# A change to a kernel

A Trainium2 kernel in raw Bass. Each change is traced through the code before it is run; then its result is given, and at the end why.

## The inputs

From the reference program:

~~~python
kernel_name = 'mk_pixart_resid_d2_seqx_r8_7ea5da'
~~~

The reference program's inputs, by name, type and shape:

~~~text
x: float32 [2, 512, 128]
cond_1024: float32 [2, 128]
ctx_1024: float32 [2, 77, 128]
mask_BxS_bf0: bool [2, 512]
mask_BxS2_bf0: bool [2, 77]
L0_xcond_attn1_wq: float32 [128, 1024]
L0_xcond_attn1_wk: float32 [128, 1024]
L0_xcond_attn1_wv: float32 [128, 1024]
L0_xcond_attn1_wo: float32 [1024, 128]
L0_xcond_attn1_bo: float32 [128]
L0_xcond_attn2_wq: float32 [128, 1024]
L0_xcond_attn2_wk: float32 [128, 1024]
L0_xcond_attn2_wv: float32 [128, 1024]
L0_xcond_attn2_wo: float32 [1024, 128]
L0_xcond_attn2_bo: float32 [128]
L0_xcond_ff_w1: float32 [128, 1024]
L0_xcond_ff_b1: float32 [1024]
L0_xcond_ff_w2: float32 [512, 128]
L0_xcond_ff_b2: float32 [128]
L0_xcond_norm1_w: float32 [128, 256]
L0_xcond_norm1_b: float32 [256]
L0_xcond_norm2_w: float32 [128, 256]
L0_xcond_norm2_b: float32 [256]
L0_xcond_norm3_w: float32 [128, 256]
L0_xcond_norm3_b: float32 [256]
L0_ffn_positions: int32 [128]
L0_ffn_theta: float32 [32]
L0_ffn_gamma1: float32 [128]
L0_ffn_gamma2: float32 [128]
L0_ffn_q_w: float32 [128, 1024]
L0_ffn_q_b: float32 [1024]
L0_ffn_k_w: float32 [128, 1024]
L0_ffn_k_b: float32 [1024]
L0_ffn_v_w: float32 [128, 1024]
L0_ffn_v_b: float32 [1024]
L0_ffn_o_w: float32 [1024, 128]
L0_ffn_o_b: float32 [128]
L0_ffn_router_w: float32 [128, 31]
L0_ffn_router_b: float32 [31]
L0_ffn_sh_w1: float32 [128, 128]
L0_ffn_sh_b1: float32 [128]
L0_ffn_sh_w2: float32 [128, 128]
L0_ffn_sh_b2: float32 [128]
L0_ffn_re_w1: float32 [31, 128, 128]
L0_ffn_re_b1: float32 [31, 128]
L0_ffn_re_w2: float32 [31, 128, 128]
L0_ffn_re_b2: float32 [31, 128]
L1_xcond_n1_w: float32 [6, 256, 128]
L1_xcond_n1_b: float32 [6, 256]
L1_xcond_n2_w: float32 [6, 256, 128]
L1_xcond_n2_b: float32 [6, 256]
L1_xcond_n3_w: float32 [6, 256, 128]
L1_xcond_n3_b: float32 [6, 256]
L1_xcond_qkv_w: float32 [6, 384, 128]
L1_xcond_so_w: float32 [6, 128, 128]
L1_xcond_cq_w: float32 [6, 128, 128]
L1_xcond_ck_w: float32 [6, 128, 128]
L1_xcond_cv_w: float32 [6, 128, 128]
L1_xcond_co_w: float32 [6, 128, 128]
L1_xcond_f1_w: float32 [6, 512, 128]
L1_xcond_f1_b: float32 [6, 512]
L1_xcond_f2_w: float32 [6, 128, 512]
L1_xcond_f2_b: float32 [6, 128]
L1_ffn_gate_w: float32 [64, 128]
L1_ffn_gate_bias: float32 [64]
L1_ffn_We_gate: float32 [64, 128, 64]
L1_ffn_We_up: float32 [64, 128, 64]
L1_ffn_We_down: float32 [64, 64, 128]
L1_ffn_Ws_gate: float32 [128, 64]
L1_ffn_Ws_up: float32 [128, 64]
L1_ffn_Ws_down: float32 [64, 128]
~~~

## The kernel

This version passes the check below. Parts that the changes do not touch are left out, as marked.

~~~python
from contextlib import ExitStack
import numpy as np
import concourse.bass as bass
from concourse import mybir
ALU = mybir.AluOpType
ACT = mybir.ActivationFunctionType
AX = mybir.AxisListType
F32 = mybir.dt.float32
BF16 = mybir.dt.bfloat16
I32 = mybir.dt.int32
U8 = mybir.dt.uint8
P = 128
B = 2
S = 512
TB = S // P
T = B * TB
CTX = 77
H = 16
DH = 64
PAIRS = H // 2
LAYERS = 6
HD = 8
# ... lines 23 to 35 left out
PAIR_D = E_D // 2
class Chain:
    def __init__(self, eng, sem):
        self.eng, self.sem, self.base, self.n = eng, sem, 0, 0
# ... lines 40 to 43 left out
    def after(self, ins):
        self.step(ins)
        self.eng.wait_ge(self.sem, self.base + self.n)
# ... lines 47 to 97 left out
    for bank in banks:
        last = pe.matmul(m.ps[:, bank, :], lhsT=m.zero[:, 0:P], rhs=m.zero[:], start=False, stop=True)
# ... lines 100 to 102 left out
def build(nc, a, debug=None):
    ctx = ExitStack()
    with ctx:
# ... lines 106 to 108 left out
        def sem(name):
            taken.append(nc.alloc_semaphore(name=name))
            return taken[-1]
# ... lines 112 to 116 left out
        m.sb, m.sem = sb, sem
# ... lines 118 to 120 left out
        m.hT = sb("hT", [P, B, S])
# ... lines 122 to 127 left out
        m.ident = sb("ident", [P, P])
        m.identb = sb("identb", [P, P], BF16)
        m.zero = sb("zero", [1, S], BF16)
        m.condT = sb("condT", [P, B])
        m.ctxT = sb("ctxT", [P, B, CTX])
# ... lines 133 to 135 left out
        m.ps = ctx.enter_context(nc.psum_tensor("ps", [P, 8, 512], F32))
        m.big = sb("big", [P, E_MOE * EW])
        m.pair = sb("pair", [P, 4 * S])
        m.cn = sb("cn", [P, T * P])
# ... lines 140 to 179 left out
        last = pe.matmul(emb[:, k, :], lhsT=normw[:, k * P:(k + 1) * P], rhs=m.condT[:], start=True, stop=True)
    last.then_inc(done, 1)
class Opening:
# ... lines 183 to 216 left out
        for one in (m.ident, m.identb):
# ... lines 218 to 237 left out
    def copy(self, act, b, bank):
        act.wait_ge(self.outer[b].turned, 1)
        self.outer[b].copy(act, bank).then_inc(self.outer[b].hT_ready, 1)
# ... lines 241 to 254 left out
    def angles(self, dve, part):
        TWO_PI = 6.283185307179586
        C1 = 6.28125
        C2 = float(np.uint32(np.float32(TWO_PI - C1).view(np.uint32) & 0xFFFFF000).view(np.float32))
# ... lines 259 to 299 left out
def norm_block(nc, m, name, k=None, first=None, add_row=None, rms_row=None, to_y=False,
               first_only=False, loads=None, later=None):
    order = m.sem(name + "_order")
    xn_ready, turned, hT_ready = m.sem(name + "_xn"), m.sem(name + "_turned"), m.sem(name + "_hT")
    emb_done, tables = m.sem(name + "_emb"), m.sem(name + "_tables")
    with nc.Block() as block:
# ... lines 306 to 308 left out
        def _(dve):
# ... lines 310 to 313 left out
            source = m.x if first_only else m.y
# ... lines 315 to 334 left out
        def _(act):
# ... lines 336 to 343 left out
            for b in range(B):
# ... lines 345 to 347 left out
                else:
                    act.activation(m.hT[:, b, :], m.ps[:, b, :], ACT.Identity, bias=m.aff[:, k, 1, b:b + 1],
                                   scale=m.aff[:, k, 0, b:b + 1]).then_inc(hT_ready, 1)
class Norm:
# ... lines 352 to 354 left out
        self.order, self.xn_ready, self.turned, self.hT_ready = \
# ... lines 356 to 366 left out
    def root(self, dve, part):
        m, c = self.m, self.c
        if part == 0:
            seed_steps(c, dve, m, TB, self.rms_row is not None)
        else:
            y, t, u, v = m.rs[:, 0:TB], m.lnt[:, 0:TB], m.lnu[:, 0:TB], m.lnv[:, 0:TB]
            c.after(dve.tensor_tensor(t, y, y, ALU.mult))
            c.after(dve.scalar_tensor_tensor(u, t, -0.5, v, ALU.mult, ALU.mult))
            c.after(dve.scalar_tensor_tensor(y, u, 1.5, y, ALU.add, ALU.mult))
# ... lines 376 to 390 left out
    def turn(self, pe, out):
        m, b = self.m, self.b
        pe.wait_ge(self.xn_ready, 1)
        for t in range(TB):
            last = pe.transpose(out[:, t * P:(t + 1) * P], m.xn[:, b * TB + t, :], m.ident[:])
        return last
    def copy(self, act, source):
        m, b, k = self.m, self.b, self.k
        if k is None:
            return act.activation(m.hT[:, b, :], source, ACT.Copy)
        return act.activation(m.hT[:, b, :], source, ACT.Identity, bias=m.aff[:, k, 1, b:b + 1],
                              scale=m.aff[:, k, 0, b:b + 1])
def self_attention_block(nc, m, name, w, w_loaded, rope=None, bias=None, tail=None, opening=None):
    causal = rope is not None
    sem = lambda s: m.sem(f"{name}_{s}")
    roped, q_ready, k_ready = sem("roped"), sem("q_ready"), sem("k_ready")
    s_done, max_done, exp_done, inverted, p_ready = \
        (sem(s) for s in ("s_done", "max_done", "exp_done", "inverted", "p_ready"))
    pv_done, cT_ready = sem("pv_done"), sem("cT_ready")
    ring = Mem()
    ring.filled = {bank: sem(f"filled{bank}") for bank in (4, 5, 7)}
    ring.emptied = {bank: sem(f"emptied{bank}") for bank in (4, 5, 7)}
    filled, emptied, place = ring.filled, ring.emptied, {}
    WQ, WK, WV, WO, WQR, WKR = (P * i for i in range(6))
    N = B * PAIRS
    STEPS = N * TB
    SCALE = 0.125
    S_BANK, PV_BANK, RING = 0, 6, (4, 5, 7)
    keys = lambda t: (t + 1) * P if causal else S
    first_q = lambda kt: kt * P if causal else 0
    half = lambda h: slice(DH * h, DH * (h + 1))
    ps = m.ps
# ... lines 423 to 425 left out
    def turned(i):
# ... lines 427 to 430 left out
    def arrived(eng, key):
        bank, use = place[key]
        eng.wait_ge(filled[bank], use)
        return bank
    def drained(eng, key):
        bank, use = place[key]
        eng.wait_ge(emptied[bank], use)
    ring.arrived, ring.drained = arrived, drained
    with nc.sbuf_tensor(name + "_q", [P, 3, S], F32) as qT, \
            nc.sbuf_tensor(name + "_k", [P, 3, S], F32) as kT, \
            nc.sbuf_tensor(name + "_rot", [P, 2, 2, S], F32) as rot, \
            nc.sbuf_tensor(name + "_v", [P, 4, TB, P], F32) as v, \
            nc.sbuf_tensor(name + "_nm", [P, 2, 2], F32) as nm, \
            nc.sbuf_tensor(name + "_sums", [P, 2, 2], F32) as sums, \
            nc.sbuf_tensor(name + "_inv", [P, 2, 2], F32) as inv, \
            nc.sbuf_tensor(name + "_p", [P, 2, 2, S], F32) as prob, \
            nc.sbuf_tensor(name + "_pT", [P, 2, TB, 2, S], F32) as probT, \
            nc.sbuf_tensor(name + "_cT", [P, 2, S], F32) as cT, nc.Block() as block:
# ... lines 449 to 466 left out
        def _(pe):
            hT = lambda n: m.hT[:, n // PAIRS, :]
            weight = lambda n, col: w[:, n % PAIRS, col:col + P]
            uses, turns, begun = dict.fromkeys(RING, 0), [], []
            def fill(key):
                bank = RING[len(turns) % len(RING)]
                turns.append(key)
                uses[bank] += 1
                place[key] = bank, uses[bank]
                if uses[bank] > 1:
                    pe.wait_ge(emptied[bank], uses[bank] - 1)
                return bank
# ... lines 479 to 515 left out
            def turn(i):
# ... lines 517 to 577 left out
        def _(act):
# ... lines 579 to 584 left out
            def exps(i):
                n, t = divmod(i, TB)
                act.wait_ge(max_done, i + 1)
                if i >= 2:
                    for key, _ in turned(i - 2):
                        arrived(act, key)
                for h in range(2):
                    act.activation(prob[:, i % 2, h, 0:keys(t)], ps[:, S_BANK + 2 * (i % 2) + h, 0:keys(t)], ACT.Exp,
                                   bias=nm[:, i % 2, h:h + 1], accum_out=sums[:, i % 2, h:h + 1]).then_inc(exp_done, 1)
            def copy_turned(i):
                n, t = divmod(i, TB)
                if t == 0 and n >= 2:
                    act.wait_ge(pv_done, (n - 1) * TB)
# ... lines 598 to 603 left out
            def copy_context(n):
                act.wait_ge(pv_done, (n + 1) * TB)
# ... lines 606 to 612 left out
                ins.then_inc(cT_ready, 1)
# ... lines 614 to 619 left out
            for i in range(STEPS):
# ... lines 621 to 628 left out
                if opening is not None and (n, t) == (PAIRS - 4, 3):
                    bank = arrived(act, "turn_norm")
                    opening.outer[1].copy(act, ps[:, bank, :]).then_inc(emptied[bank], 1)
# ... lines 632 to 636 left out
        def _(dve):
# ... lines 638 to 640 left out
            def copy_qk(n, i):
                bank = arrived(dve, ("qk"[i], n))
                if n >= 3:
                    dve.wait_ge(s_done, (n - 2) * TB)
# ... lines 645 to 649 left out
            def rotate(n, i, r):
                bank = arrived(dve, (pieces[2 * i + r], n))
                if n and r == 0:
                    dve.wait_ge((q_ready, k_ready)[i], n)
# ... lines 654 to 657 left out
            def take(n, what):
                if rope is None:
                    copy_qk(n, "qk".index(what))
                else:
                    rotate(n, *divmod(pieces.index(what), 2))
            def row_max(i):
                n, t = divmod(i, TB)
                first = S_BANK + 2 * (i % 2)
                dve.wait_ge(s_done, i + 1)
                dve.tensor_reduce(nm[:, i % 2, :], ps[:, first:first + 2, 0:keys(t)], AX.X, ALU.max, negate=True)\
                    .then_inc(max_done, 1)
            def weights(i):
                n, t = divmod(i, TB)
                dve.wait_ge(exp_done, 2 * (i + 1))
                c.after(dve.reciprocal(inv[:, i % 2, :], sums[:, i % 2, :]))
                for h in range(2):
                    row = prob[:, i % 2, h, 0:keys(t)]
                    dve.tensor_scalar(row, row, inv[:, i % 2, h:h + 1], None, ALU.mult).then_inc(p_ready, 1)
            def add_out(n):
                bank = arrived(dve, ("out", n))
                if n % PAIRS:
                    drained(dve, ("out", n - 1))
                b = n // PAIRS
                y = m.y[:, b * TB:(b + 1) * TB, :]
                dve.tensor_tensor(y, y, ps[:, bank, :].rearrange("p (t d) -> p t d", t=TB), ALU.add)\
                    .then_inc(emptied[bank], 1)
            for what in pieces:
                take(0, what)
            row_max(0)
            row_max(1)
            weights(0)
            for what in pieces:
                take(1, what)
            for i in range(STEPS):
                n, t = divmod(i, TB)
                if n + 2 < N and t in (1, 2):
                    for what in at_step[t - 1]:
                        take(n + 2, what)
                if i + 2 < STEPS:
                    row_max(i + 2)
                if i + 1 < STEPS:
                    weights(i + 1)
                if t == 0 and n >= 3:
                    add_out(n - 3)
                    if n - 3 == PAIRS - 1 and tail is not None:
                        drained(dve, ("out", PAIRS - 1))
                if opening is not None:
                    if (n, t) == (4, 2):
                        drained(dve, ("out", 1))
                    opening.later(dve, n, t)
                if tail is not None:
                    tail.vector(dve, n, t, ring)
            for n in range(N - 3, N):
# ... lines 711 to 965 stand in the diff
        sp.dma_start(w[:, p0:p1, :], source[:, p0:p1, :]).then_inc(loaded, 16)
def stage_a(nc, a, m):
    w1_loaded = [m.sem(f"A1_w_loaded{i}") for i in range(3)]
    w2_loaded = [m.sem(f"A2_w_loaded{i}") for i in range(3)]
    later_loaded = m.sem("later_loaded")
    C4 = 4
    sem = lambda s: m.sem("A3_" + s)
    loaded, g_done, a_done, gelu_done, u_ready, f_done, y_added = \
        (sem(s) for s in ("loaded", "g_done", "a_done", "gelu_done", "u_ready", "f_done", "y_added"))
    norm2 = [Norm(m, f"A2n{b}", b, k=1, add_row=R_BO2) for b in range(B)]
    norm3 = [Norm(m, f"A3n{b}", b, k=2, add_row=R_FB2) for b in range(B)]
    with nc.sbuf_tensor("A_out", [P, S], F32) as out, nc.sbuf_tensor("A3_w1", [P, 8 * P], F32) as w1, nc.sbuf_tensor("A3_b1", [P, 8], F32) as b1, \
            nc.sbuf_tensor("A3_w2", [P, C4, P], F32) as w2:
        with nc.sbuf_tensor("A1_w", [P, PAIRS, 4 * P], F32) as w_self, \
                nc.sbuf_tensor("A2_w", [P, PAIRS, 4 * P], F32) as w_cross:
            def loads(sp):
                load_pairs(sp, w_self, a["A1_w"], w1_loaded)
                load_pairs(sp, w_cross, a["A2_w"], w2_loaded)
                sp.dma_start(w1[:], a["A_w1"]).then_inc(loaded, 16)
                sp.dma_start(b1[:], a["A_b1"]).then_inc(loaded, 16)
                sp.dma_start(w2[:], a["A_w2"]).then_inc(loaded, 16)
                sp.dma_start(m.normw_later[:], a["norm_w"][:, 3 * 2 * P:21 * 2 * P]).then_inc(later_loaded, 16)
                sp.dma_start(m.bias[:], a["B_bias"]).then_inc(later_loaded, 16)
            self_attention_block(nc, m, "A1", w_self, w1_loaded, tail=norm_tail(norm2[0]),
                                 opening=Opening(m, a, loads))
            cross_attention_block(nc, m, "A2", w_cross, w2_loaded, out, norm2[1], norm3[0])
        feed_forward_a(nc, m, w1, b1, w2, loaded, g_done, a_done, gelu_done, u_ready, f_done, y_added, later_loaded,
                       out, norm3[1])
def norm_tail(norm):
    tail = Mem()
    def tensor(pe, u, kt, ring):
        if (u, kt) == (PAIRS + 4, 3):
            bank = ring.fill("turn_tail")
            norm.turn(pe, norm.m.ps[:, bank, :]).then_inc(ring.filled[bank], 1)
    def scalar(act, u, kt, ring):
        if (u, kt) == (PAIRS + 4, 3):
            bank = ring.arrived(act, "turn_tail")
            norm.copy(act, norm.m.ps[:, bank, :]).then_inc(ring.emptied[bank], 1)
    def vector(dve, u, kt, ring):
        if (u, kt) == (PAIRS + 2, 1):
            norm.begin(dve)
            norm.stats(dve)
        for part in range(4):
            if (u, kt) == (PAIRS + 2 + (part + 2) // 4, (part + 2) % 4):
                norm.root(dve, part)
        if (u, kt) == (PAIRS + 3, 2):
            norm.apply(dve)
    tail.tensor, tail.scalar, tail.vector = tensor, scalar, vector
    return tail
def feed_forward_a(nc, m, w1, b1, w2, loaded, g_done, a_done, gelu_done, u_ready, f_done, y_added, later_loaded,
                   out, head):
    C4 = 4
    o_turned, out_added = m.sem("A3_o_turned"), m.sem("A3_out_added")
    with nc.sbuf_tensor("A3_g", [P, 2, S], F32) as g, nc.sbuf_tensor("A3_u", [P, B, C4, S], F32) as u, \
            nc.Block() as block:
        @block.sync
        def _(sp):
            sp.wait_ge(later_loaded, 32)
        @block.tensor
        def _(pe):
            for t in range(TB):
                last = pe.transpose(m.ps[:, 6, t * P:(t + 1) * P], out[:, t * P:(t + 1) * P], m.ident[:])
            last.then_inc(o_turned, 1)
            pe.wait_ge(loaded, 48)
            for b in range(B):
                if b:
                    pe.wait_ge(head.hT_ready, 1)
                for i in range(C4):
                    n = b * C4 + i
                    if n >= 2:
                        pe.wait_ge(gelu_done, n - 1)
                    pe.matmul(m.ps[:, n % 2, :], lhsT=w1[:, (C4 + i) * P:(C4 + i + 1) * P], rhs=m.hT[:, b, :],
                              start=True, stop=True).then_inc(g_done, 1)
                    if n >= 2:
                        pe.wait_ge(u_ready, n - 1)
                    pe.matmul(m.ps[:, 2 + n % 2, :], lhsT=w1[:, i * P:(i + 1) * P], rhs=m.hT[:, b, :],
                              start=True, stop=True).then_inc(a_done, 1)
                if b == 0:
                    head.turn(pe, m.ps[:, 7, :]).then_inc(head.turned, 1)
# ... lines 1045 to 1051 left out
        @block.scalar
        def _(act):
            act.wait_ge(loaded, 48)
            for n in range(B * C4):
                act.wait_ge(g_done, n + 1)
                if n >= 2:
                    act.wait_ge(u_ready, n - 1)
                act.activation(g[:, n % 2, :], m.ps[:, n % 2, :], ACT.Gelu,
                               bias=b1[:, C4 + n % C4:C4 + n % C4 + 1]).then_inc(gelu_done, 1)
                if n == C4 - 1:
                    act.wait_ge(head.turned, 1)
                    head.copy(act, m.ps[:, 7, :]).then_inc(head.hT_ready, 1)
        @block.vector
        def _(dve):
            dve.wait_ge(o_turned, 1)
            y = m.y[:, TB:2 * TB, :]
            dve.tensor_tensor(y, y, m.ps[:, 6, :].rearrange("p (t d) -> p t d", t=TB), ALU.add).then_inc(out_added, 1)
            dve.wait_ge(out_added, 1)
            head.begin(dve)
            head.stats(dve)
            dve.wait_ge(loaded, 48)
            for b in range(B):
                for i in range(C4):
                    n = b * C4 + i
                    dve.wait_ge(gelu_done, n + 1)
                    dve.wait_ge(a_done, n + 1)
                    dve.scalar_tensor_tensor(u[:, b, i, :], m.ps[:, 2 + n % 2, :], b1[:, i:i + 1], g[:, n % 2, :],
                                             ALU.add, ALU.mult).then_inc(u_ready, 1)
                    if n < 2:
                        head.root(dve, 2 * n)
                        head.root(dve, 2 * n + 1)
                    if n == 2:
                        head.apply(dve)
            c = Chain(dve, y_added)
# ... lines 1086 to 1091 left out
def stage_b(nc, a, m, e):
    w_loaded = m.sem("B_w_loaded")
    wa_loaded = [m.sem(f"B1_w_loaded{i}") for i in range(3)]
    def loads(sp):
        load_pairs(sp, wa, a["B_w"], wa_loaded)
        for i in range(E_MOE // B_CHUNK):
            part = slice(i * B_CHUNK, (i + 1) * B_CHUNK)
            sp.dma_start(e.w[:, part, :], a["B_ew"][part].rearrange("e p c -> p e c")).then_inc(w_loaded, 16)
        sp.dma_start(e.b2, a["B_b2"]).then_inc(w_loaded, 16)
        sp.dma_start(e.rw[:], a["B_rw"]).then_inc(w_loaded, 16)
        sp.dma_start(e.rb[:], a["B_rb"].rearrange("(o e) -> o e", o=1).broadcast_to([P, E_R])).then_inc(w_loaded, 16)
    with nc.sbuf_tensor("B1_w", [P, PAIRS, 6 * P], F32) as wa, \
            nc.sbuf_tensor("B3_small", [P, ROUTER_SMALL], F32) as small:
        norm_block(nc, m, "B0n", first=True, rms_row=R_G1, to_y=True, add_row=R_OB, loads=loads,
                   later=m.normw_later)
        tail = batch0_tail(m, e, Router(m, "B3", e, small, 0), w_loaded)
        self_attention_block(nc, m, "B1", wa, wa_loaded, rope=((m.cosq, m.sinq), (m.cos[:], m.sin[:])), bias=m.bias, tail=tail)
EXPERT_LOADS = E_MOE // B_CHUNK + 3
ROUTER_SMALL = TB * (E_R + 1 + 2 * TOPK_PAD + 8 + 1)
class Router(Norm):
    def __init__(self, m, name, e, small, b):
        super().__init__(m, name, b, rms_row=R_G2)
        self.e = e
        self.logits_done, self.l_ready, self.e_done, self.gates_ready, self.g_turned, self.gT_ready = \
            (m.sem(f"{name}_{s}") for s in ("logits_done", "l_ready", "e_done", "gates_ready", "g_turned", "gT_ready"))
# ... lines 1117 to 1122 left out
        self.nm, self.ssum = part(1), part(1)
# ... lines 1124 to 1130 left out
    def shift(self, dve, source):
        c = self.c
        c.step(dve.memset(self.aff[:, :, E_R:TOPK_PAD], -1.0))
        c.after(dve.tensor_tensor(self.lg, source[:, 0:TB * 32].rearrange("p (t e) -> p t e", e=32)[:, :, 0:E_R],
                                  self.e.rb[:].rearrange("p (o e) -> p o e", o=1).broadcast_to([P, TB, E_R]), ALU.add))
        c.after(dve.tensor_reduce(self.nm[:, :, 0], self.lg, AX.X, ALU.max))
        dve.tensor_tensor(self.lg, self.lg, self.nm.broadcast_to([P, TB, E_R]), ALU.subtract).then_inc(self.l_ready, 1)
    def exps(self, act):
        act.wait_ge(self.l_ready, 1)
        act.activation(self.aff[:, :, 0:E_R], self.lg, ACT.Exp).then_inc(self.e_done, 1)
# ... lines 1141 to 1163 left out
def batch0_tail(m, e, r, w_loaded):
    tail = Mem()
    ps = m.ps
    def tensor(pe, u, kt, ring):
        if (u, kt) == (PAIRS + 4, 3):
            bank = ring.fill("turn_tail")
            r.turn(pe, ps[:, bank, :]).then_inc(ring.filled[bank], 1)
        if (u, kt) == (PAIRS + 5, 1):
            pe.wait_ge(w_loaded, 16 * EXPERT_LOADS)
# ... lines 1173 to 1178 left out
    def scalar(act, u, kt, ring):
        if (u, kt) == (PAIRS + 4, 3):
            bank = ring.arrived(act, "turn_tail")
            r.copy(act, ps[:, bank, :]).then_inc(ring.emptied[bank], 1)
# ... lines 1183 to 1205 left out
    tail.tensor, tail.scalar, tail.vector = tensor, scalar, vector
# ... lines 1207 to 1214 left out
HALF = 64
# ... lines 1216 to 1412 left out
CONSTS_SMALL = 6
CONSTS = CONSTS_SMALL + 2
# ... lines 1415 to 1432 left out
D_STRIDE = 30
# ... lines 1434 to 1436 left out
def experts_plan():
    last = [(UNITS - B + b) * WINDOW + VECTOR[b]["FEED_BACK"][0] for b in range(B)]
    plan = {"PE": [], "ACT": [], "DVE": []}
    begin = 0
    for b in range(B):
# ... lines 1442 to 1450 left out
        for half in range(2):
            plan["DVE"].append((at + 114 + 14 * ROUTE_PARTS + 28 * half, "split_gates", b, half))
        begin = max(begin, at + D_EXPERTS)
        for e in range(STEPS_D + 1):
            place = begin + e * D_STRIDE
# ... lines 1456 to 1509 left out
    d.hT = flat[:, 0:2 * S].rearrange("p (b s) -> p b s", b=B)
# ... lines 1511 to 1559 left out
        nm, nmp = sb("nm", [P, 2, TB, 2, 2]), sb("nmp", [P, 2, TB, 8], BF16)
        nmT = sb("nmT", [8, 2, S], BF16)
        nmx, nmpx = sb("nmx", [P, TB, H]), sb("nmpx", [P, TB, 4, 2, H], BF16)
        nmTx = sb("nmTx", [P, S], BF16)
        prob = m.big[:, 0:8 * S].rearrange("p (i j k s) -> p i j k s", i=2, j=2, k=2)
# ... lines 1565 to 1578 left out
        cn = m.cn[:].rearrange("p (b t d) -> p b t d", b=B, d=P)
        cT = sb("cT", [P, S])
        qx = sb("qx", [P, S])
        rotx = m.hT
        hT = sb("hT", [P, S])
        ps = m.ps
        SCALE = 1.0 / float(np.sqrt(np.float32(HD)))
        S_BANK, ST_BANK, PV_BANK, RING = 0, 2, 4, (5, 6, 7)
# ... lines 1587 to 1601 left out
        w_loaded = (w_loaded0, w_loaded1)
# ... lines 1603 to 1608 left out
        y_added = m.sem("C_y_added")
# ... lines 1610 to 1614 left out
        filled = {0: filled0, 1: filled1, 2: filled2, 3: filled3, 4: filled4, 5: filled5, 6: filled6, 7: filled7}
        emptied = {0: emptied0, 1: emptied1, 2: emptied2, 3: emptied3, 4: emptied4, 5: emptied5, 6: emptied6, 7: emptied7}
        place = {}
        def arrived(eng, key):
            bank, use = place[key]
            eng.wait_ge(filled[bank], use)
            return bank
        def drained(eng, key):
            bank, use = place[key]
            eng.wait_ge(emptied[bank], use)
        layer = lambda n: n // B
        weight = lambda n, col: w[:, layer(n) % 2, col:col + P]
# ... lines 1627 to 1645 left out
                def fill(key):
                    turns.append(key)
                    return take(key, RING[(len(turns) - 1) % len(RING)])
# ... lines 1649 to 1658 left out
                def turn_max(n, q):
                    pe.wait_ge(nm_ready, n * QUADS + q + 1)
                    bank = fill(("nmT", n, q))
                    out = ps[0:8, bank, 0:S // 2].bitcast(BF16)
                    for t in range(TB):
                        last = pe.transpose(out[:, t * P:(t + 1) * P], nmp[:, q % 2, t, :], m.identb[:])
                    last.then_inc(filled[bank], 1)
# ... lines 1666 to 2131 left out
                def exps(n, j, hp):
                    q, kt, pq = tile_T_of(j)
                    g = n * 16 + j // 2
                    if g >= 2:
                        act.wait_ge(pv_done, g - 1)
                    bank = arrived(act, ("st", n, j, hp))
                    act.activation(prob[:, kt % 2, pq, 1 - hp, :], ps[:, bank, :], ACT.Exp, scale=SCALE)\
                        .then_inc(emptied[bank], 1)
# ... lines 2140 to 2142 left out
                def copy_max(n, q):
                    bank = arrived(act, ("nmT", n, q))
                    if n or q >= 2:
                        act.wait_ge(max_stacked, (n * QUADS + q - 1) * 32)
                    act.activation(nmT[:, q % 2, :], ps[0:8, bank, 0:S // 2].bitcast(BF16), ACT.Copy)\
                        .then_inc(emptied[bank], 1)
                def copy_context(c, k):
                    bank = arrived(act, ("cT", c, k))
                    act.activation(cT[:], ps[:, bank, :], ACT.Copy).then_inc(emptied[bank], 1)
# ... lines 2152 to 2297 left out
                def row_max(n, i, hp):
                    q, pq, t = tile_of(i)
                    bank = arrived(dve, ("s", n, i, hp))
                    dve.tensor_reduce(nm[:, q % 2, t, pq, hp:hp + 1], ps[:, bank, :], AX.X, ALU.max,
                                      negate=True).then_inc(emptied[bank], 1)
                def split_max(n, q):
                    drained(dve, ("s", n, 8 * q + 7, 1))
                    if n or q >= 2:
                        k = n * QUADS + q - 2
                        arrived(dve, ("nmT", k // QUADS, k % QUADS))
                    two = nmp[:, q % 2, :, :].rearrange("p t (h w k) -> p w t h k", h=2, w=2)
                    source = nm[:, q % 2, :, :, :].rearrange("p t k h -> p t h k")
                    c_.after(dve.tensor_copy(two[:, 0], source))
                    dve.tensor_tensor(two[:, 1], source, two[:, 0], ALU.subtract).then_inc(nm_ready, 1)
# ... lines 2312 to 2324 left out
                def add_out(c, k):
                    bank = arrived(dve, ("out", c, k))
                    dve.tensor_tensor(tiles(c), tiles(c), ps[:, bank, :].rearrange("p (t d) -> p t d", t=TB), ALU.add)\
                        .then_inc(emptied[bank], 1)
# ... lines 2329 to 2672 left out
    half = DH // 2
# ... lines 2674 to 2677 left out
    w1 = cat([i[f + "re_w1"], i[f + "sh_w1"][None]])
    w2 = cat([i[f + "re_w2"], i[f + "sh_w2"][None]])
    b1 = cat([i[f + "re_b1"], i[f + "sh_b1"][None]])
# ... lines 2681 to 2684 left out
    head, dim = 2 * (row % 8) + row // HALF, row % HALF // 8
    headx = 4 * (row % 32 // HD) + row // 32
    dimx = row % HD
    place, turned = head * HD + dim, head * HD + rolled(dim)
# ... lines 2689 to 2720 left out
~~~

## The check

Each version is built for the chip and then run in the instruction-level simulator with its race detector on. The run must end, and the outputs must be finite and agree with the reference within bounds. A version can fail by a data race, a semaphore race, a deadlock, NaN or inf, wrong values, a read of memory that it has not written, or a refusal by the build. The simulator fills memory that was never written with NaN and refuses most reads of bytes that still belong to an earlier tile.

## Change 1, to the kernel above

~~~diff
--- before.py
+++ after.py
@@ -711,255 +711,237 @@
                 add_out(n)
 def cross_attention_block(nc, m, name, w, w_loaded, out, head, tail):
     sem = lambda s: m.sem(f"{name}_{s}")
-    ones_zeroed, consts_set = sem("ones_zeroed"), sem("consts_set")
-    kp_done, vp_done, k_ready, v_ready = sem("kp_done"), sem("vp_done"), sem("k_ready"), sem("v_ready")
-    q_done, q_ready, s_done, max_done, split_order = \
-        (sem(s) for s in ("q_done", "q_ready", "s_done", "max_done", "split_order"))
-    nm_ready, nm_turned, nmT_ready = sem("nm_ready"), sem("nm_turned"), sem("nmT_ready")
-    st_done, exp_done, den_done, pv_done, inverted, cn_ready = \
-        (sem(s) for s in ("st_done", "exp_done", "den_done", "pv_done", "inverted", "cn_ready"))
-    out_done, oT_ready, o_turned, y_added = sem("out_done"), sem("oT_ready"), sem("o_turned"), sem("y_added")
-    TAIL_ADDED = 1
+    kp_done, vp_done, zeroed, k_ready, v_ready = \
+        (sem(s) for s in ("kp_done", "vp_done", "zeroed", "k_ready", "v_ready"))
+    s_done, nm_ready, shifted, exp_done, weigh_order, p_ready = \
+        (sem(s) for s in ("s_done", "nm_ready", "shifted", "exp_done", "weigh_order", "p_ready"))
+    p_turned, pT_ready, pv_done, cT_ready = (sem(s) for s in ("p_turned", "pT_ready", "pv_done", "cT_ready"))
+    RING = (4, 5, 6, 7)
+    filled = {bank: sem(f"filled{bank}") for bank in RING}
+    emptied = {bank: sem(f"emptied{bank}") for bank in RING}
+    place = {}
     WQ, WK, WV, WO = (P * i for i in range(4))
     N = B * PAIRS
     SCALE = 0.125
-    S_BANK, ST_BANK, PV_BANK, DEN_BANK, OUT_BANK, MISC = 0, 2, 4, 5, 6, 7
-    CONSTS = 4
+    C2 = 2 * CTX
+    S_BANK, T_BANK = 0, 2
     half = lambda h: slice(DH * h, DH * (h + 1))
     ps = m.ps
+    def arrived(eng, key):
+        bank, use = place[key]
+        eng.wait_ge(filled[bank], use)
+        return bank
+    def drained(eng, key):
+        bank, use = place[key]
+        eng.wait_ge(emptied[bank], use)
     with nc.sbuf_tensor(name + "_q", [P, 3, S], F32) as qT, \
-            nc.sbuf_tensor(name + "_k", [P, PAIRS, B, CTX], F32) as kT, \
+            nc.sbuf_tensor(name + "_k", [P, PAIRS, B, C2], F32) as kT, \
             nc.sbuf_tensor(name + "_v", [CTX, B, PAIRS, P], F32) as v, \
-            nc.sbuf_tensor(name + "_nm", [P, 2, 2, TB], F32) as nm, \
-            nc.sbuf_tensor(name + "_nmp", [P, TB, P], BF16) as nmp, \
-            nc.sbuf_tensor(name + "_nmT", [P, 2, S], BF16) as nmT, \
-            nc.sbuf_tensor(name + "_ones2", [P, CTX], BF16) as ones2, \
-            nc.sbuf_tensor(name + "_ones", [P, DH], F32) as ones, \
-            nc.sbuf_tensor(name + "_p", [CTX, 2, 2, S], F32) as prob, \
-            nc.sbuf_tensor(name + "_den", [P, S], F32) as den, \
-            nc.sbuf_tensor(name + "_cn", [P, 2, S], F32) as cn, \
-            nc.sbuf_tensor(name + "_oT", [P, S], F32) as oT, nc.Block() as block:
+            nc.sbuf_tensor(name + "_nm", [P, 2, 2 * TB], F32) as nm, \
+            nc.sbuf_tensor(name + "_sums", [P, 2 * TB], F32) as sums, \
+            nc.sbuf_tensor(name + "_p", [P, 2, 2 * TB, CTX], F32) as prob, \
+            nc.sbuf_tensor(name + "_pT", [CTX, 2, 2, S], F32) as probT, \
+            nc.sbuf_tensor(name + "_cT", [P, 2, S], F32) as cT, nc.Block() as block:
+        scored = lambda: ps[:, S_BANK:S_BANK + 2, 0:2 * C2].rearrange("p g (c k) -> p g c k", k=CTX)
+        tiles = lambda one: one.rearrange("p (g c) -> p g c", g=2)
         @block.gpsimd
         def _(pool):
-            pool.memset(ones2[:], 0.0).then_inc(ones_zeroed, 1)
-            pool.memset(nmp[:], 0.0).then_inc(consts_set, 1)
-            pool.memset(ones[:], 1.0).then_inc(consts_set, 1)
-            pool.wait_ge(ones_zeroed, 1)
-            pool.wait_ge(consts_set, 2)
-            for h in range(2):
-                pool.memset(ones2[DH * h:DH * h + 2, :], 1.0).then_inc(consts_set, 1)
-                pool.wait_ge(consts_set, 3 + h)
+            pool.memset(kT[DH:P, :, :, 0:CTX], 0.0).then_inc(zeroed, 1)
+            pool.memset(kT[0:DH, :, :, CTX:C2], 0.0).then_inc(zeroed, 1)
         @block.tensor
         def _(pe):
             weight = lambda n, col: w[:, n % PAIRS, col:col + P]
+            uses, turns = dict.fromkeys(RING, 0), []
+            def fill(key):
+                bank = RING[len(turns) % len(RING)]
+                turns.append(key)
+                uses[bank] += 1
+                place[key] = bank, uses[bank]
+                if uses[bank] > 1:
+                    pe.wait_ge(emptied[bank], uses[bank] - 1)
+                return bank
             def queries(n):
-                if n == 0:
-                    pe.wait_ge(v_ready, 2 * B)
-                elif n == 1:
-                    pe.wait_ge(q_ready, 1)
-                else:
-                    pe.wait_ge(nmT_ready, n - 1)
-                pe.matmul(ps[:, MISC, :], lhsT=weight(n, WQ), rhs=m.hT[:, n // PAIRS, :], start=True, stop=True)\
-                    .then_inc(q_done, 1)
+                if n == PAIRS:
+                    drained(pe, "head")
+                bank = fill(("q", n))
+                pe.matmul(ps[:, bank, :], lhsT=weight(n, WQ), rhs=m.hT[:, n // PAIRS, :], start=True, stop=True)\
+                    .then_inc(filled[bank], 1)
             def scores(n):
                 b, p = divmod(n, PAIRS)
-                pe.wait_ge(q_ready, n + 1)
+                drained(pe, ("q", n))
                 if n:
-                    pe.wait_ge(max_done, n)
+                    pe.wait_ge(shifted, n)
+                for t in range(TB):
+                    last = pe.matmul(ps[:, S_BANK + t // 2, t % 2 * C2:(t % 2 + 1) * C2],
+                                     lhsT=qT[:, n % 3, t * P:(t + 1) * P], rhs=kT[:, p, b, :], start=True, stop=True)
+                last.then_inc(s_done, 1)
+            def turn(n):
+                pe.wait_ge(p_ready, n + 1)
+                if n:
+                    pe.wait_ge(pT_ready, n)
                 for t in range(TB):
                     for h in range(2):
-                        last = pe.matmul(ps[:, S_BANK + h, t * CTX:(t + 1) * CTX],
-                                         lhsT=qT[half(h), n % 3, t * P:(t + 1) * P], rhs=kT[half(h), p, b, :],
-                                         start=True, stop=True)
-                last.then_inc(s_done, 1)
-            def turn_max(n):
-                pe.wait_ge(nm_ready, n + 1)
-                pe.wait_ge(q_ready, min(n + 2, N))
-                out = ps[:, MISC, 0:S // 2].bitcast(BF16)
-                for t in range(TB):
-                    last = pe.transpose(out[:, t * P:(t + 1) * P], nmp[:, t, :], m.identb[:])
-                last.then_inc(nm_turned, 1)
-            def scores_T(n):
-                b, p = divmod(n, PAIRS)
-                pe.wait_ge(nmT_ready, n + 1)
-                if n:
-                    pe.wait_ge(exp_done, n)
-                for h in range(2):
-                    pe.matmul(ps[0:CTX, ST_BANK + h, :], lhsT=kT[half(h), p, b, :], rhs=qT[half(h), n % 3, :],
-                              start=True, stop=False)
-                for h in range(2):
-                    last = pe.matmul(ps[0:CTX, ST_BANK + h, :], lhsT=ones2[half(h), :], rhs=nmT[half(h), n % 2, :],
-                                     start=False, stop=True)
-                last.then_inc(st_done, 1)
+                        last = pe.transpose(ps[0:CTX, T_BANK + h, t * P:(t + 1) * P], prob[:, n % 2, 2 * t + h, :],
+                                            m.ident[:])
+                last.then_inc(p_turned, 1)
             def weigh(n):
                 b, p = divmod(n, PAIRS)
-                pe.wait_ge(exp_done, n + 1)
-                if n:
-                    pe.wait_ge(cn_ready, n)
+                pe.wait_ge(pT_ready, n + 1)
+                bank = fill(("c", n))
                 for h in range(2):
-                    last = pe.matmul(ps[half(h), DEN_BANK, :], lhsT=ones[0:CTX, :], rhs=prob[:, n % 2, h, :],
+                    last = pe.matmul(ps[half(h), bank, :], lhsT=v[:, b, p, half(h)], rhs=probT[:, n % 2, h, :],
                                      start=True, stop=True)
-                last.then_inc(den_done, 1)
-                for h in range(2):
-                    last = pe.matmul(ps[half(h), PV_BANK, :], lhsT=v[:, b, p, half(h)], rhs=prob[:, n % 2, h, :],
-                                     start=True, stop=True)
-                last.then_inc(pv_done, 1)
+                last.then_inc(filled[bank], 1)
             def project_out(n):
-                b, p = divmod(n, PAIRS)
-                pe.wait_ge(cn_ready, n + 1)
-                if p == 0:
-                    if b:
-                        pe.wait_ge(y_added, TAIL_ADDED)
-                    else:
-                        pe.wait_ge(head.hT_ready, 1)
-                pe.matmul(ps[:, OUT_BANK, :], lhsT=weight(n, WO), rhs=cn[:, n % 2, :], start=p == 0,
-                          stop=p == PAIRS - 1).then_inc(out_done, 1)
-            def turn_out(source):
+                drained(pe, ("c", n))
+                bank = fill(("out", n))
                 for t in range(TB):
-                    last = pe.transpose(ps[:, OUT_BANK, t * P:(t + 1) * P], source[:, t * P:(t + 1) * P], m.ident[:])
-                last.then_inc(o_turned, 1)
+                    last = pe.matmul(ps[:, bank, t * P:(t + 1) * P], lhsT=cT[:, n % 2, t * P:(t + 1) * P],
+                                     rhs=weight(n, WO), start=True, stop=True)
+                last.then_inc(filled[bank], 1)
             for part in range(3):
                 pe.wait_ge(w_loaded[part], 16)
             for p in range(PAIRS):
-                if p in (2, 4, 6):
-                    pe.wait_ge(k_ready, p // 2)
+                if p in (4, 6):
+                    pe.wait_ge(k_ready, p - 2)
                 last = pe.matmul(ps[:, p // 2 % 2, p % 2 * B * CTX:(p % 2 + 1) * B * CTX], lhsT=weight(p, WK),
                                  rhs=m.ctxT[:], start=True, stop=True)
                 if p % 2:
                     last.then_inc(kp_done, 1)
             for b in range(B):
                 for q in range(2):
-                    pe.matmul(ps[0:CTX, 4 + 2 * b + q, :], lhsT=m.ctxT[:, b, :],
-                              rhs=w[:, 4 * q:4 * q + 4, WV:WV + P], start=True, stop=True).then_inc(vp_done, 1)
+                    bank = fill(("v", b, q))
+                    pe.matmul(ps[0:CTX, bank, :], lhsT=m.ctxT[:, b, :],
+                              rhs=w[:, 4 * q:4 * q + 4, WV:WV + P], start=True, stop=True).then_inc(filled[bank], 1)
             queries(0)
             queries(1)
-            pe.wait_ge(consts_set, CONSTS)
-            pe.wait_ge(k_ready, PAIRS // 2)
+            pe.wait_ge(k_ready, PAIRS)
             scores(0)
-            turn_max(0)
             for u in range(N):
                 if u + 2 < N:
                     queries(u + 2)
                 if u + 1 < N:
                     scores(u + 1)
-                scores_T(u)
                 if u:
                     weigh(u - 1)
-                if u + 1 < N:
-                    turn_max(u + 1)
+                turn(u)
                 if u == 2:
-                    head.turn(pe, ps[:, OUT_BANK, :]).then_inc(head.turned, 1)
-                if u == PAIRS + 2:
-                    pe.wait_ge(oT_ready, 1)
-                    turn_out(oT)
+                    bank = fill("head")
+                    head.turn(pe, ps[:, bank, :]).then_inc(filled[bank], 1)
                 if u >= 2:
                     project_out(u - 2)
-            pe.wait_ge(max_done, N)
-            tail.turn(pe, ps[:, S_BANK, :]).then_inc(tail.turned, 1)
+                if u == N - 1:
+                    bank = fill("tail")
+                    tail.turn(pe, ps[:, bank, :]).then_inc(filled[bank], 1)
             weigh(N - 1)
             project_out(N - 2)
             project_out(N - 1)
         @block.scalar
         def _(act):
             def copy_q(n):
-                act.wait_ge(q_done, n + 1)
-                act.activation(qT[:, n % 3, :], ps[:, MISC, :], ACT.Copy).then_inc(q_ready, 1)
-            def copy_max(n):
-                act.wait_ge(nm_turned, n + 1)
-                act.activation(nmT[:, n % 2, :], ps[:, MISC, 0:S // 2].bitcast(BF16), ACT.Copy).then_inc(nmT_ready, 1)
+                bank = arrived(act, ("q", n))
+                if n >= 3:
+                    act.wait_ge(s_done, n - 2)
+                act.activation(qT[:, n % 3, :], ps[:, bank, :], ACT.Copy, scale=SCALE).then_inc(emptied[bank], 1)
             def exps(n):
-                act.wait_ge(st_done, n + 1)
+                act.wait_ge(shifted, n + 1)
+                act.activation(prob[:, n % 2, :, :], prob[:, n % 2, :, :], ACT.Exp).then_inc(exp_done, 1)
+            def copy_turned(n):
+                act.wait_ge(p_turned, n + 1)
                 if n >= 2:
-                    act.wait_ge(pv_done, n - 1)
-                act.activation(prob[:, n % 2, :, :], ps[0:CTX, ST_BANK:ST_BANK + 2, :], ACT.Exp, scale=SCALE)\
-                    .then_inc(exp_done, 1)
-            def copy_out(b):
-                act.wait_ge(out_done, (b + 1) * PAIRS)
-                act.activation((oT, out)[b][:], ps[:, OUT_BANK, :], ACT.Copy).then_inc(oT_ready, 1)
+                    arrived(act, ("c", n - 2))
+                act.activation(probT[:, n % 2, :, :], ps[0:CTX, T_BANK:T_BANK + 2, :], ACT.Copy).then_inc(pT_ready, 1)
+            def copy_context(n):
+                bank = arrived(act, ("c", n))
+                if n >= 2:
+                    arrived(act, ("out", n - 2))
+                act.activation(cT[:, n % 2, :], ps[:, bank, :], ACT.Copy).then_inc(emptied[bank], 1)
             for b in range(B):
                 for q in range(2):
-                    act.wait_ge(vp_done, 2 * b + q + 1)
-                    act.activation(v[:, b, 4 * q:4 * q + 4, :],
-                                   ps[0:CTX, 4 + 2 * b + q, :].rearrange("p (k d) -> p k d", d=P), ACT.Copy)\
-                        .then_inc(v_ready, 1)
+                    bank = arrived(act, ("v", b, q))
+                    act.activation(v[:, b, 4 * q:4 * q + 4, :], ps[0:CTX, bank, :].rearrange("p (k d) -> p k d", d=P),
+                                   ACT.Copy).then_inc(emptied[bank], 1)
             copy_q(0)
             copy_q(1)
-            copy_max(0)
+            exps(0)
             for u in range(N):
                 if u + 2 < N:
                     copy_q(u + 2)
-                exps(u)
                 if u + 1 < N:
-                    copy_max(u + 1)
+                    exps(u + 1)
+                if u:
+                    copy_context(u - 1)
+                copy_turned(u)
                 if u == 2:
-                    act.wait_ge(head.turned, 1)
-                    head.copy(act, ps[:, OUT_BANK, :]).then_inc(head.hT_ready, 1)
-                if u == PAIRS + 1:
-                    copy_out(0)
-            act.wait_ge(tail.turned, 1)
-            tail.copy(act, ps[:, S_BANK, :]).then_inc(tail.hT_ready, 1)
-            copy_out(1)
+                    bank = arrived(act, "head")
+                    head.copy(act, ps[:, bank, :]).then_inc(emptied[bank], 1)
+                if u == N - 1:
+                    bank = arrived(act, "tail")
+                    tail.copy(act, ps[:, bank, :]).then_inc(emptied[bank], 1)
+            copy_context(N - 1)
         @block.vector
         def _(dve):
-            c = Chain(dve, split_order)
-            def row_max(n):
+            c = Chain(dve, weigh_order)
+            def shift(n):
                 dve.wait_ge(s_done, n + 1)
-                dve.tensor_reduce(nm[:, n % 2, :, :], ps[:, S_BANK:S_BANK + 2, 0:TB * CTX]
-                                  .rearrange("p h (t k) -> p h t k", k=CTX), AX.X, ALU.max, negate=True)\
-                    .then_inc(max_done, 1)
-            def split_max(n):
-                dve.wait_ge(max_done, n + 1)
-                if n:
-                    dve.wait_ge(nm_turned, n)
-                two = nmp[:].rearrange("p t (h c) -> p h t c", h=2)
-                c.after(dve.tensor_copy(two[:, :, :, 0], nm[:, n % 2, :, :]))
-                dve.tensor_tensor(two[:, :, :, 1], nm[:, n % 2, :, :], two[:, :, :, 0], ALU.subtract)\
-                    .then_inc(nm_ready, 1)
-            def normalise(n):
-                dve.wait_ge(den_done, n + 1)
-                dve.reciprocal(den[:], ps[:, DEN_BANK, :]).then_inc(inverted, 1)
-                dve.wait_ge(inverted, n + 1)
-                dve.wait_ge(pv_done, n + 1)
+                dve.tensor_reduce(tiles(nm[:, n % 2, :]), scored(), AX.X, ALU.max).then_inc(nm_ready, 1)
+                dve.wait_ge(nm_ready, n + 1)
                 if n >= 2:
-                    dve.wait_ge(out_done, n - 1)
-                dve.tensor_tensor(cn[:, n % 2, :], ps[:, PV_BANK, :], den[:], ALU.mult).then_inc(cn_ready, 1)
-            def add_out(b, count):
-                dve.wait_ge(o_turned, count)
+                    dve.wait_ge(p_turned, n - 1)
+                dve.tensor_tensor(prob[:, n % 2, :, :].rearrange("p (g c) k -> p g c k", g=2), scored(),
+                                  nm[:, n % 2, :].rearrange("p (g c o) -> p g c o", g=2, o=1)
+                                  .broadcast_to([P, 2, TB, CTX]), ALU.subtract).then_inc(shifted, 1)
+            def weights(n):
+                dve.wait_ge(exp_done, n + 1)
+                c.after(dve.tensor_reduce(sums[:], prob[:, n % 2, :, :], AX.X, ALU.add))
+                c.after(dve.reciprocal(sums[:], sums[:]))
+                dve.tensor_tensor(prob[:, n % 2, :, :], prob[:, n % 2, :, :],
+                                  sums[:].rearrange("p (c o) -> p c o", o=1).broadcast_to([P, 2 * TB, CTX]), ALU.mult)\
+                    .then_inc(p_ready, 1)
+            def add_out(n):
+                bank = arrived(dve, ("out", n))
+                if n % PAIRS:
+                    drained(dve, ("out", n - 1))
+                b = n // PAIRS
                 y = m.y[:, b * TB:(b + 1) * TB, :]
-                dve.tensor_tensor(y, y, ps[:, OUT_BANK, :].rearrange("p (t d) -> p t d", t=TB), ALU.add)\
-                    .then_inc(y_added, 1)
-                dve.wait_ge(y_added, count)
+                dve.tensor_tensor(y, y, ps[:, bank, :].rearrange("p (t d) -> p t d", t=TB), ALU.add)\
+                    .then_inc(emptied[bank], 1)
+            dve.wait_ge(zeroed, 2)
             for i in range(PAIRS // 2):
                 dve.wait_ge(kp_done, i + 1)
-                dve.tensor_copy(kT[:, 2 * i:2 * i + 2, :, :], ps[:, i % 2, 0:2 * B * CTX]
-                                .rearrange("p (k b c) -> p k b c", k=2, b=B)).then_inc(k_ready, 1)
-            dve.wait_ge(consts_set, CONSTS)
+                for h in range(2):
+                    dve.tensor_copy(kT[half(h), 2 * i:2 * i + 2, :, h * CTX:(h + 1) * CTX],
+                                    ps[half(h), i % 2, 0:2 * B * CTX].rearrange("p (k b c) -> p k b c", k=2, b=B))\
+                        .then_inc(k_ready, 1)
             head.begin(dve)
             head.stats(dve)
-            row_max(0)
-            split_max(0)
+            shift(0)
+            weights(0)
             for u in range(N):
                 if u + 1 < N:
-                    row_max(u + 1)
-                    split_max(u + 1)
-                if u:
-                    normalise(u - 1)
+                    shift(u + 1)
+                if u >= 3:
+                    if u == 3:
+                        drained(dve, "head")
+                    add_out(u - 3)
+                if u + 1 < N:
+                    weights(u + 1)
                 if u < 2:
                     head.root(dve, 2 * u)
                     head.root(dve, 2 * u + 1)
                 if u == 1:
                     head.apply(dve)
                 if u == PAIRS + 2:
-                    add_out(0, TAIL_ADDED)
-                if u == PAIRS + 3:
+                    drained(dve, ("out", PAIRS - 1))
                     tail.begin(dve)
                     tail.stats(dve)
-                if u in (PAIRS + 4, PAIRS + 5):
-                    tail.root(dve, 2 * (u - PAIRS - 4))
-                    tail.root(dve, 2 * (u - PAIRS - 4) + 1)
-                if u == PAIRS + 6:
+                if u in (PAIRS + 3, PAIRS + 4):
+                    tail.root(dve, 2 * (u - PAIRS - 3))
+                    tail.root(dve, 2 * (u - PAIRS - 3) + 1)
+                if u == PAIRS + 5:
                     tail.apply(dve)
-            normalise(N - 1)
+            for n in range(N - 3, N):
+                add_out(n)
 W_PARTS = ((0, 1), (1, 4), (4, PAIRS))
 def load_pairs(sp, w, source, w_loaded):
     for (p0, p1), loaded in zip(W_PARTS, w_loaded):
~~~

### Trace

**Step 1, the diff in order (one hunk, `cross_attention_block`).**
- Semaphores: the old set goes; `zeroed`, `k_ready`, `shifted`, `p_ready`, `p_turned`, `pT_ready` and per-bank `filled`/`emptied` for banks 4 to 7 come in.
- Tensors: `kT` widens to `[P, PAIRS, B, 154]`; `prob` becomes `[P, 2, 8, 77]`; `sums`, `probT` and `cT` are new; `nmp`, `nmT`, `ones2`, `ones`, `den`, `cn` and `oT` go.
- Pool: it zeroes two quarters of `kT`.
- PE: ring `fill`, block-form scores in banks 0 and 1, `turn` into banks 2 and 3, `weigh`, and `project_out` straight into token layout.
- ACT: `copy_q` with scale, in-place `exps`, `copy_turned`, `copy_context`; `copy_out` goes.
- DVE: `shift`, `weights`, `add_out`, and a new placing of the tail.
- The parameters `out`, `head` and `tail` keep their places in the signature.

**Step 2, kT.** Pool zeroes partitions 64 to 127 of columns 0:77 and partitions 0 to 63 of columns 77:154. DVE copies fill the other two quarters after `dve.wait_ge(zeroed, 2)`. Both increments must have happened for 2, so the wait is not ambiguous. PE waits `k_ready` 8 = 4 trips × 2 halves before `scores(0)`. The projections at p=4 and p=6 wait 2 and 4, which frees banks 0 and 1. Every byte is written, and PE is ordered after it.

**Step 3, scores and shift.** For t=0..3 the bank is t//2 and the columns start at 0 or 154, ending at 308 ≤ 512. Each is a single matmul with `start=True`, so the second clearing the bank's bits harms nothing: the Trainium skill's PSUM page says `first_mm` clears bits, not data. `scored()` gives [128, 2, 4, 77] with c = 2(t%2)+h, so the index g·4+c equals 2t+h, the index `turn` uses. The max is not negated and is subtracted, with a `nm_ready` wait between. `shift(n)` writes `prob[n%2]` after `p_turned` ≥ n−1, so transpose n−2 has finished. The scale has moved onto `qT`. The values are consistent. `scores(n)` waits `shifted` ≥ n before overwriting banks 0 and 1.

**Step 4, does the ring deadlock?** Fills: v→4,5,6,7; q0→4, q1→5; u=0: q2→6; u=1: q3→7, c0→4; u=2: q4→5, c1→6, head→7, out0→4; u=3: q5→5, c2→6, out1→7; u=4: q6→4, c3→5, out2→6.
- At u=2 the head fill needs q3 copied (ACT trip 1, `s_done` ≥ 1), and `head.turn` needs `xn_ready` from `head.apply` in DVE trip 1, which follows `weights(2)` there. `weights(2)` needs `exps(2)` in ACT trip 1, issued before `copy_context(0)`. No cycle.
- At u=4, q6 waits for out0 to be drained by `add_out(0)` in DVE trip 3, behind `shift(4)`, whose scores PE issued in trip 3, and `drained(dve, "head")`, satisfied by ACT trip 2.
- Middle, u=6: q8 waits for out2, added in DVE trip 5; `queries(8)` also drains the head, long done.
- End: c13, out12, c14, out13, tail, c15, out14, out15. c15 waits for out12, added in DVE trip 15; out15 waits for out13, added in the closing loop. No cycle appears.

**Step 5, can an emptied wait be met by different increments?** ACT empties c, q, v, head and tail; DVE empties out. A bank's next use begins only after PE has waited for the previous emptying, so the increments on one semaphore are serial. The `place` table is filled while the PE function is traced, which precedes the other two.

**Step 6, remaining attention data.** `copy_turned(n)` waits for c(n−2), guarding `probT`; `copy_context(n)` waits for out(n−2), guarding `cT`. `weigh(0)` reads `v` after q0..q3 have waited for all four v banks to be emptied. `project_out` computes cTᵀ·WO, giving [token, d], which matches the `p (t d)` add. `add_out` chains on `drained(("out", n-1))`. Tail stats at u=10 follow `add_out(7)` and its drain. The tail's copy into `m.hT[:, 0]` at u=15 comes after batch 0's last query, n=7.

**Step 7, space.** New tensors add up to 6144+9856+8192+64+32+4928+8192+4096 = 41504 bytes against about 39200 before. Growth is near 2.3 KiB; the total cannot be formed from the printed lines.

**Step 8, removed writer of `out`.** The deleted `copy_out(1)` ran `act.activation((oT, out)[b][:], ...)`, with b=1 choosing `out`. Who writes `out` now? In the new body the name appears only in the signature: keys such as `("out", n)` are strings, and `add_out` writes `m.y`. `stage_a` still allocates `A_out` `[P, S]`, passes it here, then to `feed_forward_a`; no printed line of `stage_a` writes it.

**Step 9, the reader.** The printed `feed_forward_a`, outside the hunk, still opens with `pe.transpose(m.ps[:, 6, ...], out[:, t * P:(t + 1) * P], m.ident[:])` for t=0..3, with no wait in front. DVE then adds bank 6 into `m.y[:, TB:2 * TB, :]` and runs `head.begin` and `head.stats` on that. So all 512 columns of `out` are read without ever having been written in this tensor. Had the bytes been finite, batch 1 would carry a surplus addend, since `add_out(8..15)` has already summed the whole attention output into `y`. The left-out lines of `feed_forward_a` come after this read and cannot supply it.

**Step 10, weighing.** The attention block itself traces cleanly, its riskiest point being the ring, closed in step 4. The fault certain on every schedule is the first instruction group of the feed-forward block, which transposes the unwritten `A_out`. The NaN filling would follow from there into bank 6, so NaN is the other name this might take; the origin is the unwritten read. The forecast is a failure by a read of memory never written.

Verdict before the run: it reads memory that it has not written, or goes out of bounds (chance of passing: 4 in 100).

### Result

The version produced NaN or inf.

~~~text
NonfiniteError: ps has 65536 nan elements, 100%
~~~

## Trying a fix

Steps 8 and 9 found it. The 65536 NaN elements of `ps` match 128 × 512, the whole of bank 6 filled from unwritten `A_out`. Since `add_out` already sums batch 1 into `m.y`, the repair must remove the stale transposes and addition, rather than write `out` again.

~~~diff
--- before.py
+++ after.py
@@ -998,5 +998,4 @@
                    out, head):
     C4 = 4
-    o_turned, out_added = m.sem("A3_o_turned"), m.sem("A3_out_added")
     with nc.sbuf_tensor("A3_g", [P, 2, S], F32) as g, nc.sbuf_tensor("A3_u", [P, B, C4, S], F32) as u, \
             nc.Block() as block:
@@ -1006,7 +1005,4 @@
         @block.tensor
         def _(pe):
-            for t in range(TB):
-                last = pe.transpose(m.ps[:, 6, t * P:(t + 1) * P], out[:, t * P:(t + 1) * P], m.ident[:])
-            last.then_inc(o_turned, 1)
             pe.wait_ge(loaded, 48)
             for b in range(B):
@@ -1046,8 +1042,4 @@
         @block.vector
         def _(dve):
-            dve.wait_ge(o_turned, 1)
-            y = m.y[:, TB:2 * TB, :]
-            dve.tensor_tensor(y, y, m.ps[:, 6, :].rearrange("p (t d) -> p t d", t=TB), ALU.add).then_inc(out_added, 1)
-            dve.wait_ge(out_added, 1)
             head.begin(dve)
             head.stats(dve)
~~~

Nothing printed reads `A_out` any more, and batch 1 of `m.y` keeps the sum of `add_out(8)` to `add_out(15)`. `head.begin` now relies on the block boundary for that order, as `head.begin` of the cross-attention block already does after the self-attention additions. A left-out line that waits for `out_added` or uses the removed names would fail, but none is likely. A later numerical fault could still have been hidden. Chance of passing: 88 in 100.

The patched version passed the check.

The run confirms that the removed names, on which the forecast guessed at left-out lines, were not needed, and that no later fault fails the check; the patched version was not run on a chip. The patch cures the fault and keeps the change. `A_out` stays allocated and passed on, with no use in a printed line; dropping it in `stage_a` and both signatures would finish the clean-up. The three hunks were tested only together.

## Why change 1 failed

The deciding rule stands in the check: the simulator fills never-written memory with NaN. Before the change, `copy_out(1)` filled these bytes through `(oT, out)[b][:]`. On a chip (not run) the code would add whatever bytes SBUF held there to batch 1's `m.y`, so the values could be wrong with nothing to flag them.

The trace in hindsight. The trace found the right origin, but step 10 put "a read of memory never written" first and kept NaN as the other name; the run reported NaN. Steps 8 and 9 decided it.

Step 1 is false in saying `k_ready` is among the semaphores that "come in" and that "the old set goes". The old code already had `k_ready`, and `kp_done`, `s_done`, `nm_ready`, `exp_done` and `pv_done` stay as names too.

The recounts hold: 41504 bytes new, 39194 old, and the ring banks through out15. The patched version leaves the new attention block as it was and passes in the simulator. Step 4 rested on left-out lines: that `head.apply` raises `xn_ready`, and what `begin` and `stats` wait for, stand in the part of `Norm` not printed. The deleted write and the remaining read of steps 8 and 9 are both printed.

To carry over. When a change deletes the write of a buffer that other code can still reach, as a parameter or otherwise, search that code for remaining reads, and for an addition that the new code already performs.
